# A change to a kernel

A Trainium2 kernel in Tile for eight cores. Each change is traced through the code before it is run; then its result is given, and at the end why.

## The inputs

From the reference program:

~~~python
kernel_name = 'mk_conv_attn_hybrid_d2_conv_nchw512_r2_f0da52'
~~~

The reference program's inputs, by name, type and shape, before any split over the cores:

~~~text
x: bfloat16 [16, 256, 32, 32]
L0_conv_norm_w: bfloat16 [256]
L0_conv_norm_b: bfloat16 [256]
L0_conv_qkv_w: bfloat16 [768, 256]
L0_conv_qkv_b: bfloat16 [768]
L0_conv_proj_w: bfloat16 [256, 256]
L0_conv_proj_b: bfloat16 [256]
L1_ffn_weight: bfloat16 [256, 256]
L1_ffn_bias: bfloat16 [256]
~~~

## The kernel

This version passes the check below.

~~~python
import concourse.bass as bass
import concourse.tile as tile
from concourse import mybir
from concourse.libnrt import PhysicalAddress, get_dma_mask_from_physical, logical_to_physical_core_id
from concourse.masks import make_identity
F32 = mybir.dt.float32
BF16 = mybir.dt.bfloat16
AF = mybir.ActivationFunctionType
OP = mybir.AluOpType
AX = mybir.AxisListType
ET = mybir.EngineType
N_IMG = 2
T = 1024
NT = 8
CH = 256
CT = CH // 128
NCH = T // CH
VW = 260
HB = 4
def input_shard_spec():
    return {"x": (("core_a", "core_b", "hbm"), None, None, None)}
def kernel(tc, ins, outs):
    nc = tc.nc
    x = ins["x"]
    out = outs[0].rearrange("(r b) (h p) y z -> b h p r (y z)", p=128, b=N_IMG)
    groups = [list(range(8))]
    with (
        tc.sbuf_pool(name="const", bufs=1) as cp,
        tc.sbuf_pool(name="img", bufs=2) as ip,
        tc.sbuf_pool(name="work", bufs=2) as wp,
        tc.sbuf_pool(name="small", bufs=6) as sp,
        tc.psum_pool(name="ps_s", bufs=2) as ps_s,
        tc.psum_pool(name="ps_a", bufs=2) as ps_a,
        tc.psum_pool(name="ps_m", bufs=2) as ps_m,
    ):
        nc.scalar.preload_act_table_set("natural_log_exp_and_others")
        X = [ip.tile([128, 2, T], BF16, name="X") for _ in range(N_IMG)]
        def load_x(b, h, eng):
            eng.dma_start(out=X[b][:, h, :], in_=x[b].rearrange("(h p) y z -> h p (y z)", p=128)[h])
        load_x(0, 0, nc.sync)
        load_x(0, 1, nc.scalar)
        wqkv = cp.tile([128, 6, 256], BF16, name="wqkv")
        nc.sync.dma_start(out=wqkv[:], in_=ins["L0_conv_qkv_w"].rearrange("(k p) c -> p k c", p=128))
        vrow = cp.tile([12, 128], BF16, name="vrow")
        nc.sync.dma_start(out=vrow[0:2, :], in_=ins["L0_conv_norm_w"].rearrange("(k p) -> k p", p=128))
        nc.sync.dma_start(out=vrow[2:4, :], in_=ins["L0_conv_norm_b"].rearrange("(k p) -> k p", p=128))
        nc.sync.dma_start(out=vrow[4:10, :], in_=ins["L0_conv_qkv_b"].rearrange("(k p) -> k p", p=128))
        nc.sync.dma_start(out=vrow[10:12, :], in_=ins["L1_ffn_bias"].rearrange("(k p) -> k p", p=128))
        wproj = cp.tile([128, 2, 256], BF16, name="wproj")
        nc.sync.dma_start(out=wproj[:], in_=ins["L0_conv_proj_w"].rearrange("(k p) c -> p k c", p=128))
        bp_row = cp.tile([1, 256], BF16, name="bp_row")
        nc.sync.dma_start(out=bp_row[:], in_=ins["L0_conv_proj_b"].rearrange("(o c) -> o c", o=1))
        load_x(1, 0, nc.sync)
        load_x(1, 1, nc.sync)
        wffn = cp.tile([128, 2, 256], BF16, name="wffn")
        nc.sync.dma_start(out=wffn[:], in_=ins["L1_ffn_weight"].rearrange("(k p) c -> p k c", p=128))
        ident = cp.tile([128, 128], BF16, name="ident")
        make_identity(nc, ident[:])
        gmat = cp.tile([128, 128], F32, name="gmat")
        nc.gpsimd.memset(gmat[:], 0.0)
        for g in range(4):
            nc.gpsimd.memset(gmat[32 * g:32 * g + 32, 32 * g:32 * g + 32], 1.0 / 32768)
        onesm = cp.tile([128, 128], F32, name="onesm")
        nc.gpsimd.memset(onesm[:], 1.0 / 65536)
        ones_bf = cp.tile([128, 128], BF16, name="ones_bf")
        nc.gpsimd.memset(ones_bf[:], 1.0)
        neg1 = cp.tile([128, 1], F32, name="neg1")
        nc.gpsimd.memset(neg1[:], -1.0)
        V, XT, TN = [], [], []
        for b in range(N_IMG):
            V.append([cp.tile([128, VW], BF16, name=f"V{b}{j}") for j in range(NT)])
            TN.append([cp.tile([128, VW], BF16, name=f"TN{b}{j}") for j in range(NT)])
            XT.append([cp.tile([128, 256], BF16, name=f"XT{b}{j}") for j in range(NT)])
            for j in range(NT):
                nc.gpsimd.memset(V[b][j][:, 256:257], 1.0)
                nc.gpsimd.memset(TN[b][j][:, 256:257], 1.0)
        OB = [[cp.tile([128, 2, CH], BF16, name=f"ob{b}{c}") for c in range(NCH)] for b in range(N_IMG)]
        stage = cp.tile([128, N_IMG, NCH, 7, 2 * CH], BF16, name="stage")
        def load_vecs():
            pv = ps_m.tile([128, 12], BF16, name="m")
            nc.tensor.transpose(pv[:], vrow[:], ident[0:12, 0:12])
            vf = cp.tile([128, 12], F32, name="vf")
            nc.vector.tensor_copy(out=vf[:], in_=pv[:])
            vecs = cp.tile([128, 12], BF16, name="vecs")
            nc.vector.tensor_copy(out=vecs[:], in_=pv[:])
            return vf, vecs
        def weights_attn():
            A = cp.tile([128, 2, 256], BF16, name="A")
            wpT = cp.tile([128, 2, 256], BF16, name="wpT")
            wvp = cp.tile([128, 2, 256], BF16, name="wvp")
            kb = cp.tile([128, 2], F32, name="kb")
            bvb = cp.tile([128, 2, 128], BF16, name="bvb")
            pm = ps_m.tile([128, 2, 256], F32, name="m")
            for hc in range(2):
                for k in range(2):
                    nc.tensor.matmul(pm[:, hc, :], lhsT=wqkv[:, k, hc * 128:hc * 128 + 128],
                                     rhs=wqkv[:, 2 + k, :], start=k == 0, stop=k == 1)
            nc.vector.tensor_copy(out=A[:], in_=pm[:])
            pt = ps_m.tile([128, 2, 256], BF16, name="m")
            for a in range(2):
                for k in range(2):
                    nc.tensor.transpose(pt[:, k, a * 128:a * 128 + 128],
                                        wproj[:, a, k * 128:k * 128 + 128], ident[:])
            nc.scalar.activation(wpT[:], pt[:], AF.Copy)
            pm = ps_m.tile([128, 2, 256], F32, name="m")
            for hc in range(2):
                for k in range(2):
                    nc.tensor.matmul(pm[:, hc, :], lhsT=wqkv[:, 4 + k, hc * 128:hc * 128 + 128],
                                     rhs=wpT[:, k, :], start=k == 0, stop=k == 1)
            nc.scalar.activation(wvp[:], pm[:], AF.Copy)
            pk = ps_m.tile([128, 2], F32, name="m")
            for hc in range(2):
                for k in range(2):
                    nc.tensor.matmul(pk[:, hc:hc + 1], lhsT=wqkv[:, 2 + k, hc * 128:hc * 128 + 128],
                                     rhs=vecs[:, 4 + k:5 + k], start=k == 0, stop=k == 1)
            nc.vector.tensor_copy(out=kb[:], in_=pk[:])
            for k in range(2):
                nc.vector.tensor_scalar(bvb[:, k, :], ones_bf[:], vf[:, 8 + k:9 + k], None, OP.mult)
            return A, wpT, wvp, kb, bvb
        def weights_ffn():
            tot = cp.tile([128, 2], F32, name="tot")
            nc.vector.tensor_reduce(out=tot[:, 0:1], in_=wffn[:], axis=AX.XY, op=OP.add)
            nc.vector.tensor_reduce(out=tot[:, 1:2], in_=wffn[:], axis=AX.XY, op=OP.add,
                                    apply_absolute_value=True)
            pm = ps_m.tile([128, 2], F32, name="m")
            nc.tensor.matmul(pm[:], lhsT=onesm[:], rhs=tot[:], start=True, stop=True)
            mg = cp.tile([128, 2], F32, name="mg")
            nc.vector.tensor_copy(out=mg[:], in_=pm[:])
            gt = wp.tile([128, 2, 256], BF16, name="z")
            lt = wp.tile([128, 2, 256], BF16, name="z")
            sg = cp.tile([128, 2, 256], BF16, name="sg")
            nc.vector.tensor_scalar(gt[:], wffn[:], mg[:, 0:1], 0.0, OP.subtract, OP.is_gt)
            nc.vector.tensor_scalar(lt[:], wffn[:], mg[:, 0:1], 0.0, OP.subtract, OP.is_lt)
            nc.vector.tensor_tensor(sg[:], gt[:], lt[:], OP.subtract)
            g7 = cp.tile([128, 1], F32, name="g7")
            nc.vector.tensor_scalar(g7[:], mg[:, 1:2], 7.0, None, OP.mult)
            qb = cp.tile([128, 2], F32, name="qb")
            nc.vector.tensor_scalar(qb[:], vf[:, 10:12], 7.0, 192.0, OP.mult, OP.add)
            return sg, g7, qb
        def gn_sums(b, split):
            me = sp.tile([128, 2, 2], F32, name="gme")
            if split:
                junk = wp.tile([128, T], BF16, name="sq")
                nc.scalar.activation(junk[:], X[b][:, 1, :], AF.Copy, accum_out=me[:, 0, 1:2])
                nc.scalar.activation(junk[:], X[b][:, 1, :], AF.Square, accum_out=me[:, 1, 1:2])
            nh = 1 if split else 2
            for h in range(nh):
                st = sp.tile([128, 2, 6], F32, name="gst")
                for n in range(2):
                    nc.vector.bn_stats(out=st[:, n, :], in_=X[b][:, h, n * 512:n * 512 + 512])
                mv = sp.tile([128, 2], F32, name="gmv")
                nc.vector.bn_aggr(out=mv[:], in_=st[:])
                nc.vector.tensor_scalar(me[:, 0, h:h + 1], mv[:, 0:1], 1024.0, None, OP.mult)
                sq = sp.tile([128, 1], F32, name="gsq")
                nc.vector.scalar_tensor_tensor(sq[:], mv[:, 0:1], mv[:, 0:1], mv[:, 1:2], OP.mult, OP.add)
                nc.vector.tensor_scalar(me[:, 1, h:h + 1], sq[:], 1024.0, None, OP.mult)
            return me
        def gn_coef(me):
            nw, nb = vf[:, 0:2], vf[:, 2:4]
            pg = ps_m.tile([128, 4], F32, name="m")
            nc.tensor.matmul(pg[:], lhsT=gmat[:], rhs=me[:].rearrange("p a h -> p (a h)"), start=True, stop=True)
            gm = sp.tile([128, 4], F32, name="ggm")
            nc.vector.tensor_copy(out=gm[:], in_=pg[:])
            va = sp.tile([128, 2], F32, name="gva")
            nc.vector.tensor_tensor(va[:], gm[:, 0:2], gm[:, 0:2], OP.mult)
            nc.vector.tensor_tensor(va[:], gm[:, 2:4], va[:], OP.subtract)
            nc.vector.tensor_scalar(va[:], va[:], 0.0, 1e-5, OP.max, OP.add)
            rs = sp.tile([128, 2], F32, name="grs")
            nc.scalar.activation(rs[:], va[:], AF.Ln)
            nc.scalar.activation(rs[:], rs[:], AF.Exp, scale=-0.5)
            s = ip.tile([128, 2], F32, name="gs")
            nc.vector.tensor_tensor(s[:], rs[:], nw, OP.mult)
            t = ip.tile([128, 2], F32, name="gt_")
            nc.vector.tensor_tensor(t[:], gm[:, 0:2], s[:], OP.mult)
            nc.vector.tensor_tensor(t[:], nb, t[:], OP.subtract)
            return s, t
        def transpose_x(b, eng):
            for j in range(0, NT, 2):
                pt = ps_a.tile([128, 2, 2, 128], BF16, name="a")
                for q in range(2):
                    for h in range(2):
                        nc.tensor.transpose(pt[:, q, h, :], X[b][:, h, (j + q) * 128:(j + q) * 128 + 128], ident[:])
                for q in range(2):
                    o = XT[b][j + q][:]
                    i = pt[:, q].rearrange("p h t -> p (h t)")
                    if eng is nc.scalar:
                        nc.scalar.activation(o, i, AF.Copy)
                    else:
                        nc.vector.tensor_copy(out=o, in_=i)
        class Image:
            pass
        def attn1_init(im, W, s, t):
            A, wpT, wvp, kb, bvb = W
            b = im.b
            im.As = ip.tile([128, 2, 256], BF16, name="As")
            im.Wv = ip.tile([128, 2, 256], BF16, name="Wv")
            tb = ip.tile([128, 2], BF16, name="gtb")
            im.gb = ip.tile([128, 2], F32, name="gb")
            im.s = s
            for h in range(2):
                nc.vector.tensor_scalar(im.As[:, h, :], A[:, h, :], s[:, h:h + 1], None, OP.mult)
            nc.vector.tensor_copy(out=tb[:], in_=t[:])
            pk = ps_m.tile([128, 2], F32, name="m")
            for hc in range(2):
                for k in range(2):
                    nc.tensor.matmul(pk[:, hc:hc + 1], lhsT=A[:, k, hc * 128:hc * 128 + 128],
                                     rhs=tb[:, k:k + 1], start=k == 0, stop=k == 1)
            nc.vector.tensor_tensor(im.gb[:], pk[:], kb[:], OP.add)
            nc.vector.tensor_tensor(im.gb[:], im.gb[:], s[:], OP.mult)
            im.Gs = ip.tile([128, 2, T], BF16, name="Gs")
            im.rec = ip.tile([128, NT], F32, name="rec1")
            im.t1 = ip.tile([128, NT, 256], F32, name="t1")
            im.mv = ip.tile([128, NT, 2], F32, name="mv1")
            im.uT = ip.tile([128, 2, T], BF16, name="uT")
            im.E1, im.E2, im.lt = [], [], {}
        def attn1_g(im):
            for hc in range(2):
                pg = ps_s.tile([128, T], F32, name="s")
                for k in range(2):
                    for n in range(2):
                        nc.tensor.matmul(pg[:, n * 512:n * 512 + 512], lhsT=im.As[:, k, hc * 128:hc * 128 + 128],
                                         rhs=X[im.b][:, k, n * 512:n * 512 + 512], start=k == 0, stop=k == 1)
                o, sc, bi = im.Gs[:, hc, :], im.s[:, hc:hc + 1], im.gb[:, hc:hc + 1]
                if hc == 0:
                    nc.scalar.activation(o, pg[:], AF.Identity, bias=bi, scale=sc)
                else:
                    nc.vector.tensor_scalar(o, pg[:], sc, bi, OP.mult, OP.add)
        def attn1_const(im, W, t):
            A, wpT, wvp, kb, bvb = W
            for h in range(2):
                nc.vector.tensor_scalar(im.Wv[:, h, :], wvp[:, h, :], im.s[:, h:h + 1], None, OP.mult)
            tbb = ip.tile([128, 2, 128], BF16, name="tbb")
            for k in range(2):
                nc.vector.tensor_scalar(tbb[:, k, :], ones_bf[:], t[:, k:k + 1], None, OP.mult)
            pc = ps_m.tile([128, 256], F32, name="m")
            for k in range(2):
                nc.tensor.matmul(pc[:], lhsT=tbb[:, k, :], rhs=wvp[:, k, :], start=k == 0, stop=False)
            for k in range(2):
                nc.tensor.matmul(pc[:], lhsT=bvb[:, k, :], rhs=wpT[:, k, :], start=False, stop=False)
            nc.tensor.matmul(pc[:], lhsT=ones_bf[0:1, :], rhs=bp_row[:], start=False, stop=True)
            im.crow = ip.tile([128, 256], F32, name="crow")
            nc.vector.tensor_copy(out=im.crow[:], in_=pc[:])
        def attn1_s(im, j):
            b = im.b
            ps = ps_s.tile([128, T], F32, name="s")
            for k in range(2):
                for n in range(2):
                    nc.tensor.matmul(ps[:, n * 512:n * 512 + 512], lhsT=X[b][:, k, j * 128:j * 128 + 128],
                                     rhs=im.Gs[:, k, n * 512:n * 512 + 512], start=k == 0, stop=k == 1)
            e = ip.tile([128, T], BF16, name=f"E{j}")
            nc.scalar.activation(e[:], ps[:], AF.Exp, scale=1.0 / 16)
            im.E1.append(e)
        def attn1_v(im, j):
            b = im.b
            pv = ps_a.tile([128, 512], F32, name="a")
            for k in range(2):
                nc.tensor.matmul(pv[:, 0:256], lhsT=X[b][:, k, j * 128:j * 128 + 128], rhs=im.Wv[:, k, :],
                                 start=k == 0, stop=k == 1)
            nc.vector.tensor_tensor(V[b][j][:, 0:256], pv[:, 0:256], im.crow[:], OP.add)
        def attn1_av(im, i):
            b = im.b
            pa = ps_a.tile([128, 512], F32, name="a")
            for j in range(NT):
                nc.tensor.matmul(pa[:, 0:257], lhsT=im.E1[j][:, i * 128:i * 128 + 128], rhs=V[b][j][:, 0:257],
                                 start=j == 0, stop=j == NT - 1)
            nc.vector.reciprocal(im.rec[:, i:i + 1], pa[:, 256:257])
            nc.vector.scalar_tensor_tensor(im.t1[:, i, :], pa[:, 0:256], im.rec[:, i:i + 1], XT[b][i][:], OP.mult, OP.add)
            bs = sp.tile([128, 6], F32, name="bs")
            nc.vector.bn_stats(out=bs[:], in_=im.t1[:, i, :])
            nc.vector.bn_aggr(out=im.mv[:, i, :], in_=bs[:])
            if i % HB == HB - 1:
                ln1_vec(im, i - HB + 1)
        def ln1_vec(im, i0):
            b, mv = im.b, im.mv
            va = mv[:, i0:i0 + HB, 1]
            pw = sp.tile([128, 2 * HB], F32, name="pw")
            rr = sp.tile([128, HB], F32, name="rr")
            nc.vector.tensor_scalar(pw[:, 0:HB], va, 1e-5, None, OP.add)
            nc.vector.reciprocal(rr[:], pw[:, 0:HB])
            nc.vector.scalar_tensor_tensor(rr[:], va, 256.0, rr[:], OP.mult, OP.mult)
            nc.vector.tensor_scalar(pw[:, HB:], rr[:], 1e-30, None, OP.max)
            ro = sp.tile([128, 2 * HB], F32, name="ro")
            nc.scalar.activation(pw[:], pw[:], AF.Ln)
            nc.scalar.activation(ro[:, 0:HB], pw[:, 0:HB], AF.Exp, scale=-0.5)
            nc.scalar.activation(ro[:, HB:], pw[:, HB:], AF.Exp, scale=0.5)
            gg = sp.tile([128, HB], F32, name="gg")
            nc.vector.tensor_scalar(gg[:], ro[:, HB:], 1e-12, None, OP.add)
            nc.vector.reciprocal(gg[:], gg[:])
            im.dg = []
            for q in range(HB):
                i = i0 + q
                nc.vector.tensor_scalar(TN[b][i][:, 0:256], im.t1[:, i, :], mv[:, i, 0:1], ro[:, q:q + 1],
                                        OP.subtract, OP.mult)
                d = wp.tile([128, 128], BF16, name=f"dg{q}")
                nc.vector.tensor_scalar(d[:], ident[:], gg[:, q:q + 1], None, OP.mult)
                im.dg.append(d)
        def ln1_u(im, i0):
            for hc in range(2):
                pu = ps_m.tile([128, HB * 128], F32, name="m")
                for q in range(HB):
                    nc.tensor.matmul(pu[:, q * 128:q * 128 + 128], lhsT=TN[im.b][i0 + q][:, hc * 128:hc * 128 + 128],
                                     rhs=im.dg[q][:], start=True, stop=True)
                nc.scalar.activation(im.uT[:, hc, i0 * 128:i0 * 128 + HB * 128], pu[:], AF.Copy)
        def attn2_s(im, i):
            uT = im.uT
            c0 = i * 128
            ps = ps_s.tile([128, T], F32, name="s")
            pieces = [(lo, hi) for lo, hi in ((c0, 512), (max(c0, 512), T)) if lo < hi]
            for k in range(2):
                for lo, hi in pieces:
                    nc.tensor.matmul(ps[:, lo:hi], lhsT=uT[:, k, c0:c0 + 128], rhs=uT[:, k, lo:hi],
                                     start=k == 0, stop=k == 1)
            sq = wp.tile([128, T], BF16, name="sq")
            nc.scalar.activation(sq[:, c0:], ps[:, c0:], AF.Square)
            e = ip.tile([128, T], BF16, name=f"E{i}")
            nc.scalar.activation(e[:, c0:], sq[:, c0:], AF.Exp, bias=neg1[:])
            im.E2.append(e)
        def attn2_t(im, i):
            if i == NT - 1:
                return
            w = T - i * 128 - 128
            pt = ps_m.tile([128, T], BF16, name="m")
            for q in range(i + 1, NT):
                nc.tensor.transpose(pt[:, (q - i - 1) * 128:(q - i) * 128], im.E2[i][:, q * 128:q * 128 + 128], ident[:])
            lt = wp.tile([128, (NT - 1) * 128], BF16, name="LT")
            nc.vector.tensor_copy(out=lt[:, 0:w], in_=pt[:, 0:w])
            im.lt[i] = lt
        def attn2_av(im, i):
            b, c0 = im.b, i * 128
            pa = ps_a.tile([128, 512], F32, name="a")
            for j in range(NT):
                lhs = im.E2[j][:, c0:c0 + 128] if j <= i else im.lt[i][:, (j - i - 1) * 128:(j - i) * 128]
                nc.tensor.matmul(pa[:, 0:257], lhsT=lhs, rhs=TN[b][j][:, 0:257], start=j == 0, stop=j == NT - 1)
            c, q = divmod(i, CT)
            if q == 0:
                im.t3[c] = wp.tile([128, CT, 256], BF16, name="t3")
                im.mv2[c] = sp.tile([128, CT, 2], F32, name="mv2")
            t3, mv = im.t3[c], im.mv2[c]
            rec = sp.tile([128, 1], F32, name="rec2")
            nc.vector.reciprocal(rec[:], pa[:, 256:257])
            nc.vector.scalar_tensor_tensor(t3[:, q, :], pa[:, 0:256], rec[:], im.t1[:, i, :], OP.mult, OP.add)
            bs = sp.tile([128, 6], F32, name="bs")
            nc.vector.bn_stats(out=bs[:], in_=t3[:, q, :])
            nc.vector.bn_aggr(out=mv[:, q, :], in_=bs[:])
            if q == CT - 1:
                r2 = sp.tile([128, CT], F32, name="r2")
                nc.vector.tensor_scalar(r2[:], mv[:, :, 1], 1e-5, None, OP.add)
                nc.scalar.activation(r2[:], r2[:], AF.Ln)
                nc.scalar.activation(r2[:], r2[:], AF.Exp, scale=-0.5)
                z = wp.tile([128, CT, 256], BF16, name="z")
                for q in range(CT):
                    nc.vector.tensor_scalar(z[:, q, :], t3[:, q, :], mv[:, q, 0:1], r2[:, q:q + 1], OP.subtract, OP.mult)
                im.z[c] = z
        def ffn_t(im, c):
            pz = ps_m.tile([128, 2, 2, CH], BF16, name="m")
            for h in range(2):
                for q in range(CT):
                    nc.tensor.transpose(pz[:, 1, h, q * 128:q * 128 + 128], im.t3[c][:, q, h * 128:h * 128 + 128], ident[:])
            for h in range(2):
                for q in range(CT):
                    nc.tensor.transpose(pz[:, 0, h, q * 128:q * 128 + 128], im.z[c][:, q, h * 128:h * 128 + 128], ident[:])
            zT = wp.tile([128, 2, CH], BF16, name="zT")
            tT = wp.tile([128, 2, CH], F32, name="tT")
            nc.scalar.activation(zT[:], pz[:, 0], AF.Copy)
            nc.scalar.activation(tT[:], pz[:, 1], AF.Copy, bias=-192.0 / 7)
            im.zT[c], im.tT[c] = zT, tT
        def ffn_mm(im, c):
            sg, g7, qb = W2
            py = ps_a.tile([128, 2, CH], F32, name="a")
            for o in range(2):
                for k in range(2):
                    nc.tensor.matmul(py[:, o, :], lhsT=sg[:, k, o * 128:o * 128 + 128], rhs=im.zT[c][:, k, :],
                                     start=k == 0, stop=k == 1)
            qt = wp.tile([128, 2, CH], BF16, name="qt")
            for o in range(2):
                nc.scalar.activation(qt[:, o, :], py[:, o, :], AF.Identity, bias=qb[:, o:o + 1], scale=g7[:])
            nc.vector.tensor_scalar(qt[:], qt[:], 185.0, 199.0, OP.max, OP.min)
            nc.vector.scalar_tensor_tensor(OB[im.b][c][:], qt[:], 1.0 / 7, im.tT[c][:], OP.mult, OP.add)
        def gather(cc):
            for arm in tc.SwitchCoreId([ET.Pool, ET.SP], n=128):
                me = arm.logical % 8
                base = arm.logical - me
                dst = PhysicalAddress.from_phys(logical_to_physical_core_id(base, arm.node_id_4), node_id=arm.node_id_4)
                if me == 0:
                    cc.wait_entry_barrier(synchronizes=[stage[:]])
                for b in range(N_IMG):
                    for c in range(NCH):
                        sem = cc.sems[b * NCH + c]
                        ob = OB[b][c]
                        if me == 0:
                            inc = 0
                            for r in range(1, 8):
                                m = get_dma_mask_from_physical(logical_to_physical_core_id(base + r, arm.node_id_4), dst.phys)
                                inc += bin(m).count("1")
                            cc.wait_inc(sem, inc, acquire=[stage[:, b, c]])
                            st = stage[:, b, c].rearrange("p r (h t) -> h p r t", h=2)
                            for h in range(2):
                                nc.sync.dma_start(out=out[b, h, :, 1:8, c * CH:c * CH + CH], in_=st[h])
                        else:
                            cc.remote_dma(stage[:, b, c, me - 1, :], ob[:].rearrange("p h t -> p (h t)"),
                                          remote_sem=sem, pid=dst.pnc, routing_id=dst.rid,
                                          dma_engine_mask=get_dma_mask_from_physical(arm.pa.phys, dst.phys))
                        if me == 0:
                            nc.sync.dma_start(out=out[b, :, :, 0, c * CH:c * CH + CH].rearrange("h p t -> p h t"), in_=ob[:])
        with tc.collective(replica_groups=groups, shared_outs=[stage[:]], sems=N_IMG * NCH) as cc:
            ia, ib = Image(), Image()
            for b, im in enumerate((ia, ib)):
                im.b = b
                im.t3, im.mv2, im.z, im.zT, im.tT = {}, {}, {}, {}, {}
            with tc.manual_schedule(engines={ET.PE}):
                me0 = gn_sums(0, True)
                vf, vecs = load_vecs()
                W1 = weights_attn()
                transpose_x(0, nc.scalar)
                c0 = gn_coef(me0)
                attn1_init(ia, W1, *c0)
                attn1_g(ia)
                attn1_s(ia, 0)
                attn1_const(ia, W1, c0[1])
                for j in range(1, NT):
                    attn1_s(ia, j)
                    attn1_v(ia, j - 1)
                    if j == 2:
                        me1 = gn_sums(1, False)
                    if j == 4:
                        transpose_x(1, nc.vector)
                    if j == 6:
                        c1 = gn_coef(me1)
                        W2 = weights_ffn()
                    if j == 7:
                        attn1_init(ib, W1, *c1)
                attn1_v(ia, 7)
                attn1_g(ib)
                attn1_const(ib, W1, c1[1])
                for j in range(NT):
                    attn1_av(ia, j)
                    attn1_s(ib, j)
                    attn1_v(ib, j)
                    if j == 5:
                        ln1_u(ia, 0)
                steps2 = {}
                def step2(im, i):
                    if i + 2 < NT:
                        attn2_s(im, i + 2)
                    if 0 <= i + 1 < NT:
                        attn2_t(im, i + 1)
                    if i >= 3 and i % 2 == 1:
                        ffn_t(im, (i - 3) // 2)
                    if 0 <= i < NT:
                        attn2_av(im, i)
                    if i >= 4 and i % 2 == 0:
                        ffn_mm(im, (i - 4) // 2)
                attn1_av(ib, 0)
                attn1_av(ib, 1)
                ln1_u(ia, 4)
                attn1_av(ib, 2)
                step2(ia, -2)
                attn1_av(ib, 3)
                step2(ia, -1)
                attn1_av(ib, 4)
                step2(ia, 0)
                attn1_av(ib, 5)
                ln1_u(ib, 0)
                step2(ia, 1)
                attn1_av(ib, 6)
                step2(ia, 2)
                attn1_av(ib, 7)
                step2(ia, 3)
                step2(ia, 4)
                ln1_u(ib, 4)
                step2(ib, -2)
                step2(ia, 5)
                step2(ib, -1)
                step2(ia, 6)
                step2(ib, 0)
                step2(ia, 7)
                step2(ib, 1)
                step2(ia, 8)
                step2(ib, 2)
                step2(ia, 9)
                step2(ib, 3)
                step2(ia, 10)
                for i in range(4, 11):
                    step2(ib, i)
            gather(cc)
~~~

## The check

Each version is built for the chip and then run in the instruction-level simulator with its race detector on. The run must end, and the outputs must be finite and agree with the reference within bounds. A version can fail by a data race, a semaphore race, a deadlock, NaN or inf, wrong values, a read of memory that it has not written, or a refusal by the build. The simulator fills memory that was never written with NaN and refuses most reads of bytes that still belong to an earlier tile. Tile gives a tile its slot at its first write; tiles of one tag take their slots in the order in which the code first writes them, while other ready work may be reordered; a deadlock over slots is found when the kernel is built.

## Change 1, to the kernel above

~~~diff
--- before.py
+++ after.py
@@ -17,6 +17,7 @@
 NCH = T // CH
 VW = 260
 HB = 4
+REC_MIN, REC_MAX = 1e-15, 1e10
 def input_shard_spec():
     return {"x": (("core_a", "core_b", "hbm"), None, None, None)}
 def kernel(tc, ins, outs):
@@ -64,6 +65,8 @@
         nc.gpsimd.memset(onesm[:], 1.0 / 65536)
         ones_bf = cp.tile([128, 128], BF16, name="ones_bf")
         nc.gpsimd.memset(ones_bf[:], 1.0)
+        ones_f = cp.tile([128, 1], F32, name="ones_f")
+        nc.gpsimd.memset(ones_f[:], 1.0)
         neg1 = cp.tile([128, 1], F32, name="neg1")
         nc.gpsimd.memset(neg1[:], -1.0)
         V, XT, TN = [], [], []
@@ -257,12 +260,12 @@
                 nc.tensor.matmul(pv[:, 0:256], lhsT=X[b][:, k, j * 128:j * 128 + 128], rhs=im.Wv[:, k, :],
                                  start=k == 0, stop=k == 1)
             nc.vector.tensor_tensor(V[b][j][:, 0:256], pv[:, 0:256], im.crow[:], OP.add)
-        def attn1_av(im, i):
+        def attn1_av(im, i, lhs=None):
             b = im.b
             pa = ps_a.tile([128, 512], F32, name="a")
             for j in range(NT):
-                nc.tensor.matmul(pa[:, 0:257], lhsT=im.E1[j][:, i * 128:i * 128 + 128], rhs=V[b][j][:, 0:257],
-                                 start=j == 0, stop=j == NT - 1)
+                l = im.E1[j][:, i * 128:i * 128 + 128] if lhs is None else lhs[:, j * 128:j * 128 + 128]
+                nc.tensor.matmul(pa[:, 0:257], lhsT=l, rhs=V[b][j][:, 0:257], start=j == 0, stop=j == NT - 1)
             nc.vector.reciprocal(im.rec[:, i:i + 1], pa[:, 256:257])
             nc.vector.scalar_tensor_tensor(im.t1[:, i, :], pa[:, 0:256], im.rec[:, i:i + 1], XT[b][i][:], OP.mult, OP.add)
             bs = sp.tile([128, 6], F32, name="bs")
@@ -270,6 +273,42 @@
             nc.vector.bn_aggr(out=im.mv[:, i, :], in_=bs[:])
             if i % HB == HB - 1:
                 ln1_vec(im, i - HB + 1)
+        def attn1_check(im):
+            lo = sp.tile([128, NT], F32, name="lo")
+            nc.vector.tensor_scalar(lo[:], im.rec[:], REC_MIN, None, OP.is_ge)
+            ok = sp.tile([128, NT], F32, name="ok")
+            nc.vector.scalar_tensor_tensor(ok[:], im.rec[:], REC_MAX, lo[:], OP.is_le, OP.mult)
+            okm = sp.tile([128, 1], F32, name="okm")
+            nc.vector.tensor_reduce(out=okm[:], in_=ok[:], axis=AX.X, op=OP.min)
+            pf = ps_m.tile([1, 1], F32, name="m")
+            nc.tensor.matmul(pf[:], lhsT=okm[:], rhs=ones_f[:], start=True, stop=True)
+            im.flag = cp.tile([1, 1], mybir.dt.int32, name=f"flag{im.b}")
+            nc.vector.tensor_copy(out=im.flag[:], in_=pf[:])
+        def attn1_guard(im):
+            n_ok = nc.values_load(im.flag[0:1, 0:1], engines=[ET.PE, ET.Activation, ET.DVE], min_val=0, max_val=128)
+            with tc.If(n_ok < 128):
+                attn1_exact(im)
+        def attn1_exact(im):
+            b = im.b
+            for i in range(NT):
+                ps = ps_s.tile([128, T], F32, name="s")
+                for k in range(2):
+                    for n in range(2):
+                        nc.tensor.matmul(ps[:, n * 512:n * 512 + 512], lhsT=im.Gs[:, k, i * 128:i * 128 + 128],
+                                         rhs=X[b][:, k, n * 512:n * 512 + 512], start=k == 0, stop=k == 1)
+                mx = sp.tile([128, 1], F32, name="mx")
+                nc.vector.tensor_reduce(out=mx[:], in_=ps[:], axis=AX.X, op=OP.max)
+                nc.vector.tensor_scalar(mx[:], mx[:], -1.0 / 16, None, OP.mult)
+                e = wp.tile([128, T], BF16, name="sq")
+                nc.scalar.activation(e[:], ps[:], AF.Exp, bias=mx[:], scale=1.0 / 16)
+                pt = ps_m.tile([128, T], BF16, name="m")
+                for j in range(NT):
+                    nc.tensor.transpose(pt[:, j * 128:j * 128 + 128], e[:, j * 128:j * 128 + 128], ident[:])
+                et = wp.tile([128, T], BF16, name="LT")
+                nc.vector.tensor_copy(out=et[:], in_=pt[:])
+                attn1_av(im, i, et)
+                if i % HB == HB - 1:
+                    ln1_u(im, i - HB + 1)
         def ln1_vec(im, i0):
             b, mv = im.b, im.mv
             va = mv[:, i0:i0 + HB, 1]
@@ -322,7 +361,7 @@
             pt = ps_m.tile([128, T], BF16, name="m")
             for q in range(i + 1, NT):
                 nc.tensor.transpose(pt[:, (q - i - 1) * 128:(q - i) * 128], im.E2[i][:, q * 128:q * 128 + 128], ident[:])
-            lt = wp.tile([128, (NT - 1) * 128], BF16, name="LT")
+            lt = wp.tile([128, T], BF16, name="LT")
             nc.vector.tensor_copy(out=lt[:, 0:w], in_=pt[:, 0:w])
             im.lt[i] = lt
         def attn2_av(im, i):
@@ -407,27 +446,38 @@
             for b, im in enumerate((ia, ib)):
                 im.b = b
                 im.t3, im.mv2, im.z, im.zT, im.tT = {}, {}, {}, {}, {}
-            with tc.manual_schedule(engines={ET.PE}):
+            def step2(im, i):
+                if i + 2 < NT:
+                    attn2_s(im, i + 2)
+                if 0 <= i + 1 < NT:
+                    attn2_t(im, i + 1)
+                if i >= 3 and i % 2 == 1:
+                    ffn_t(im, (i - 3) // 2)
+                if 0 <= i < NT:
+                    attn2_av(im, i)
+                if i >= 4 and i % 2 == 0:
+                    ffn_mm(im, (i - 4) // 2)
+            with tc.manual_schedule(engines={ET.PE, ET.DVE, ET.Activation}):
                 me0 = gn_sums(0, True)
                 vf, vecs = load_vecs()
                 W1 = weights_attn()
-                transpose_x(0, nc.scalar)
                 c0 = gn_coef(me0)
                 attn1_init(ia, W1, *c0)
                 attn1_g(ia)
                 attn1_s(ia, 0)
                 attn1_const(ia, W1, c0[1])
+            with tc.manual_schedule(engines={ET.PE}):
                 for j in range(1, NT):
                     attn1_s(ia, j)
                     attn1_v(ia, j - 1)
+                    if j == 1:
+                        transpose_x(0, nc.vector)
                     if j == 2:
                         me1 = gn_sums(1, False)
                     if j == 4:
-                        transpose_x(1, nc.vector)
+                        c1 = gn_coef(me1)
                     if j == 6:
-                        c1 = gn_coef(me1)
                         W2 = weights_ffn()
-                    if j == 7:
                         attn1_init(ib, W1, *c1)
                 attn1_v(ia, 7)
                 attn1_g(ib)
@@ -438,22 +488,13 @@
                     attn1_v(ib, j)
                     if j == 5:
                         ln1_u(ia, 0)
-                steps2 = {}
-                def step2(im, i):
-                    if i + 2 < NT:
-                        attn2_s(im, i + 2)
-                    if 0 <= i + 1 < NT:
-                        attn2_t(im, i + 1)
-                    if i >= 3 and i % 2 == 1:
-                        ffn_t(im, (i - 3) // 2)
-                    if 0 <= i < NT:
-                        attn2_av(im, i)
-                    if i >= 4 and i % 2 == 0:
-                        ffn_mm(im, (i - 4) // 2)
+                transpose_x(1, nc.scalar)
                 attn1_av(ib, 0)
                 attn1_av(ib, 1)
                 ln1_u(ia, 4)
+                attn1_check(ia)
                 attn1_av(ib, 2)
+                attn1_guard(ia)
                 step2(ia, -2)
                 attn1_av(ib, 3)
                 step2(ia, -1)
@@ -468,18 +509,19 @@
                 step2(ia, 3)
                 step2(ia, 4)
                 ln1_u(ib, 4)
+                attn1_check(ib)
+                step2(ia, 5)
+                attn1_guard(ib)
                 step2(ib, -2)
-                step2(ia, 5)
+                step2(ia, 6)
                 step2(ib, -1)
-                step2(ia, 6)
+                step2(ia, 7)
                 step2(ib, 0)
-                step2(ia, 7)
+                step2(ia, 8)
                 step2(ib, 1)
-                step2(ia, 8)
+                step2(ia, 9)
                 step2(ib, 2)
-                step2(ia, 9)
-                step2(ib, 3)
                 step2(ia, 10)
-                for i in range(4, 11):
+                for i in range(3, 11):
                     step2(ib, i)
             gather(cc)
~~~

### Trace

1. Hunks in order.
 - `REC_MIN, REC_MAX` constants are added.
 - `ones_f` [128,1] F32 joins pool `const`.
 - `attn1_av` gains `lhs`.
 - `attn1_check` adds tags `lo`, `ok`, `okm` (pool `small`), a [1,1] PSUM tile of tag `m`, and `flag0`/`flag1`.
 - `attn1_guard` adds `values_load` and a `tc.If`. `attn1_exact` uses tags `s`, `mx`, `sq`, `m`, `LT`, and through its callees `a`, `bs`, `dg{q}` and the rest.
 - `LT` widens from 896 to 1024 columns.
 - `step2` moves up, and the opening phase becomes manual on PE, DVE and Activation.
 - `transpose_x(0)` moves to j==1 on Vector and `transpose_x(1)` to after the loop on Scalar. `gn_coef(me1)` moves to j==4 and `attn1_init(ib)` to j==6.
 - Guards are inserted and the tail of `step2` calls is reordered.

2. Space in SBUF, with 32-byte rounding, in bytes per partition.
 - Const, old: weights, constants and vectors 15,200; `V` and `TN` 17,408; `XT` 8,192; `OB` 8,192; `stage` 57,344. With the exact rows (7,456 early constants, 96 vectors, 3,616 attention weights, 1,152 ffn) that is 103,456 rather than the 106,336 which the rounded first term gives; the four rows sum to 12,320, so 15,200 is corrected to 12,320. New: `ones_f` and two flags, 96, giving 103,552.
 - `img`: 40,672 per set, times 2, is 81,344.
 - `work`: 11,264 with the wider `LT`, times 2, is 22,528.
 - `small`: 512 plus 128 new, times 6, is 3,840.
 - The sum is 211,264. The Trainium skill's SBUF page gives 224 KiB less 16 KiB of descriptor scratch, 212,992. The margin is about 1,600, so the printed tiles fit, narrowly.

3. PSUM. `s` is 4 KiB, two banks, times 2 is four banks. `a` takes two and `m` two. The new tiles reuse `s`, `m`, `a`, and [1,1] F32 fits a bank. The total stays at eight.

4. Legality in the check. `okm` [128,1] F32 and `ones_f` [128,1] F32 give a [1,1] product, the partition sum. `ok` holds 0 or 1 and the reduce takes a minimum, so 128 good partitions give exactly 128.0, copied to int32 128 by Vector from PSUM. `min_val=0, max_val=128` covers it. The comparison `n_ok < 128` skips the block for ordinary sums. `rec` has all eight columns written by `attn1_av(im, 0..7)` before each check: ia's loop ends before `attn1_check(ia)`, and ib's av 7 stands before `step2(ia, 3)`, ahead of `attn1_check(ib)`.

5. Is the exact path oriented correctly? The usual path has keys on partitions: `lhsT=X[..j..]`, `rhs=Gs`. The exact one has `lhsT=im.Gs[:, k, i*128...]`, `rhs=X`, so queries lie on partitions and keys on columns. The row maximum over X is per query. Eight 128-column transposes put keys on partitions again, and `lhs[:, j*128...]` is [key j, query i], what `V[b][j]` contracts with. Bias is -max/16 with scale 1/16. Values agree if the block runs.

6. Do bytes read by the exact path still live? `Gs`, `X`, `t1`, `rec1`, `mv1`, `uT` come from `img` with two slots for two images, so no third tile takes them. `V`, `XT`, `TN` are constant tiles. The path never reads `E1`, whose slots E2 takes over, because `lhs` is given. `ln1_vec` rebuilds `im.dg`, and `ln1_u` reads it at i = 3 and i = 7.

7. Could slots block inside the If? At guard(ia) all earlier users of `sq`, `LT`, `dg` stand before it in the code; attn1_av(ib,3), the first ib `dg` writer, comes after. At guard(ib), `step2(ia, 5)` has written lt[6] and attn2_av(ia,5) has read lt[5]. So one `LT` slot is held by lt[6] across the block, until `step2(ia, 6)`. The eight `et` tiles need a slot one at a time: et of trip i is read by attn1_av(i) before trip i+1 writes another. Slots come from a free pool, so the other slot serves trips 0, 4 and 7 alike.

8. Other slots at guard(ib): `t3` and `z` may be held by ia's chunk 2, but the exact path takes neither. `s`, `a`, `m` have no tile whose last reader is later than the guard. `sq` has none either. Nothing in the block waits for a later release.

9. Tail order. ia runs -2..10, ib -2..2 interleaved, then 3..10, so none is lost. `LT`: lt[6] ends at ia 6, ib's lt[0] arrives at ib -1, lt[1] at ib 0; two live at most. `t3`: ia 7 runs `ffn_t(2)`, leaving ia's t3[3]; ib 0 adds one, two live. ia 9 frees t3[3] before ib 2 adds the next. `z`: z[3] and ib's z[0] coexist, two. `zT` and `tT`: ia's last pair is read at ia 10, before ib 3 writes. No cycle forms.

10. Opening phase, all three engines in code order. Tag `m` goes pv, pm, pt, pm, pk, pg, pk, pc, each evacuated before its slot is needed two tiles on. `s` gets two `pg` and one `ps`, each read just after writing. `a` is unused there. The ACT functions named lie with Ln and Exp under the one preloaded set. Program order therefore cannot block on a later release.

11. Moved reads. `XT[0]` is written at j==1, read by attn1_av(ia,0) after the loop. `XT[1]` is written by `transpose_x(1, nc.scalar)` immediately before attn1_av(ib,0). `c1` exists at j==4 after `me1` at j==2; `attn1_init(ib)` at j==6 has it, and `W2` is set there before any `ffn_mm`. `step2` is defined before use.

12. Ordering across the If: `uT`, `t1`, `TN` written in it are tiles whose dependencies Tile tracks, with readers `attn2_s`, `attn2_av` placed after the guard. PSUM evacuations inside are tracked the same way. How Tile lowers `tc.If` within a manual PE order and a collective is not printed, so nothing is concluded from it.

13. Weighing: no fault follows from the printed lines. The riskiest new access is `et` in tag `LT` while lt[6] lives through guard(ib); the line `attn1_av(im, i, et)`, which ends each et before the next is written, closes it with one free slot. The SBUF margin of about 1,600 bytes is the other narrow place. The forecast is a pass, with a residual chance of a refusal or slot cycle around the If.

Verdict before the run: it passes the check (chance of passing: 71 in 100).

### Result

The version deadlocked.

~~~text
concourse.bass_interp.DeadlockException: Deadlock detected!
Tile LT_1746 (needed by I-1726, BassTileConditionalBlock from kernel.py::289) is waiting for a slot of tag 'LT' (without tag= or offset=, a tile's tag is its name) of pool 'work' (bufs=2); only 1 of that tag's slots is held (by LT_1677), but this control-flow block can't start until as many are free as its body uses.
If the tiles on a line above must be live at the same time, raise bufs= for their tag or give some of them another tag.
Core 0, ins I-2082, InstMatmult from kernel.py::350 deadlocked waiting for instruction I-1897, InstActivation from kernel.py::342 to complete in instruction I-2082
Core 0, ins I-2082, InstMatmult from kernel.py::350 deadlocked waiting for instruction I-2010, InstMatmult from kernel.py::297 to start in instruction I-2082
Core 0, ins I-2082, InstMatmult from kernel.py::350 deadlocked waiting for instruction I-1726, BassTileConditionalBlock from kernel.py::289 to start in instruction I-2082
Core 0, ins I-2083, InstMatmult from kernel.py::350 deadlocked waiting for instruction I-2074, InstActivation from kernel.py::342 to complete in instruction I-2083
Core 0, ins I-2083, InstMatmult from kernel.py::350 deadlocked waiting for instruction I-2010, InstMatmult from kernel.py::297 to start in instruction I-2083
Core 0, ins I-2083, InstMatmult from kernel.py::350 deadlocked waiting for instruction I-2082, InstMatmult from kernel.py::350 to start in instruction I-2083
Core 0, ins I-2084, InstMatmult from kernel.py::350 deadlocked waiting for instruction I-20
~~~

## Trying a fix

The message says that a conditional block cannot start until as many `LT` slots are free as its body uses. The body writes eight `et` tiles of that tag, so it needs both slots of `bufs=2`; `LT_1677` holds one. The instruction numbers place the block at `attn1_guard(ib)`, so the holder is likely lt[6]: `step2(ia, 5)` writes it in `attn2_t(ia, 6)`, and its reader, `attn2_av(ia, 6)`, stands in `step2(ia, 6)` after the guard in the fixed PE order. Step 7 wrongly let one free slot suffice. The message is cut after the third matmul. A repair can put a point without a live `LT` tile under the guard. `attn2_t(ia, 7)` writes nothing, so that point follows `step2(ia, 6)`; a separate two-slot tag would need 4,096 bytes against a margin of about 1,600.

~~~diff
--- before.py
+++ after.py
@@ -512,7 +512,7 @@
                 attn1_check(ib)
                 step2(ia, 5)
+                step2(ia, 6)
                 attn1_guard(ib)
                 step2(ib, -2)
-                step2(ia, 6)
                 step2(ib, -1)
                 step2(ia, 7)
~~~

With `step2(ia, 6)` first, lt[6] is read before the guard and both `LT` slots can be free. The `t3` tile left open for chunk 3 has a tag that the body does not use; `s`, `a`, `m`, `sq` and `dg` tiles have all their readers earlier. `step2(ib, -2)` still follows the guard, and at `attn1_guard(ia)` no `LT` tile exists yet. What remains is the narrow SBUF margin or a fault hidden behind the deadlock; a pass is likelier. Chance of passing: 85 in 100.

The patched version passed the check.

The run confirms that both `LT` slots are free at the moved guard and that no second fault which this check reports on these inputs stood behind the deadlock; the patched version was not run on a chip. The patch cures the fault for the check. It gives up the PE order in which `attn1_guard(ib)` and `step2(ib, -2)` stood between `step2(ia, 5)` and `step2(ia, 6)`. The numbers in the message exclude `attn1_guard(ia)`: `LT_1677` is numbered before the block I-1726, and the code writes no `LT` tile before `attn1_guard(ia)`. The run bears out the placement, since moving `step2(ia, 6)` ahead of `attn1_guard(ib)` was enough.

## Why change 1 failed

The message states the deciding rule: a control-flow block whose tiles of a tag are all first written in its body starts only when as many slots of that tag are free as its body uses. The release that `attn1_guard(ib)` waited for hung on a matmul that `tc.manual_schedule(engines={ET.PE})` kept behind the block's own matmuls. Before the change no conditional block used `LT`, so each `LT` tile asked for one slot at a time and two were enough.

On a chip. The build stops while the instructions are being ordered, so no program exists and nothing reaches a chip.

The trace in hindsight. Step 7 had the decisive fact, "one `LT` slot is held by lt[6] across the block, until `step2(ia, 6)`", and dismissed it with "The eight `et` tiles need a slot one at a time". That applies straight-line slot reuse to a conditional body without checking how the block obtains its slots.

Step 8's "Nothing in the block waits for a later release" is false for the block as a whole. Step 9's "No cycle forms" fails with it: its count of `LT` leaves out the block's own tiles, which stood between the write of lt[6] and its reader. Step 12 set the lowering of `tc.If` aside as not printed, although step 7 had already relied on a guess about it. Step 13 named this access as the riskiest and closed it with `attn1_av(im, i, et)`, which orders trips inside the block and frees nothing before it starts. The patched version leaves that line alone and moves the guard instead.

To carry over. When a conditional block takes tiles from a tag also used outside it, and all the tiles of that tag that its body uses are first written in the body, count all the slots its body uses as needed free at its start. Then check that no tile of that tag holds one of those slots across the block with its last reader behind the block on a manually ordered engine.
